# A change to a kernel

A Trainium2 kernel in Tile for eight cores. Each change is traced through the code before it is run; then its result is given, and at the end why.

## The kernel

This version passes the check below. Parts that the changes do not touch are left out, as marked.

~~~python
import concourse.bass as bass
from concourse import mybir
from concourse.libnrt import TRN2_NUM_CORES_PER_NODE as NODE
from concourse.libnrt import PhysicalAddress, get_dma_mask_from_physical, logical_to_physical_core_id
BF = mybir.dt.bfloat16
F = mybir.dt.float32
U32 = mybir.dt.uint32
I16 = mybir.dt.int16
I32 = mybir.dt.int32
ET = mybir.EngineType
A = mybir.AluOpType
AF = mybir.ActivationFunctionType
X = mybir.AxisListType.X
# ... lines 14 to 18 left out
def mask(src, dst, node):
    return get_dma_mask_from_physical(phys(src, node), phys(dst, node))
def input_shard_spec():
    return {"L0_attn_x": (("core_a", "core_b", "hbm"), None, None)}
def kernel(tc, ins, outs):
    nc = tc.nc
    def behind(inst, prev):
        tc.add_manual_dep(inst.ins, prev.ins.name, mybir.DependencyInfo(mybir.DependencyClass.NoSync, mybir.DependencyReason.DATA))
    with tc.tile_pool(name="cp", bufs=1) as cp, tc.tile_pool(name="sp", bufs=2) as sp:
        ap_cm = tc.tile_pool(name="ap", bufs=2)
        wp = ap_cm.__enter__()
        pp_cm = tc.tile_pool(name="pp", bufs=1, space=bass.MemoryType.PSUM)
        pp = pp_cm.__enter__()
        n_ps = [0]
# ... lines 33 to 70 stand in the diff
            nc.sync.dma_start(out=w1[:, e, :, :], in_=ins["L0_ffn_w1"][e].rearrange("(k p) h -> p k h", p=128))
            nc.sync.dma_start(out=w2[:, e, :, :], in_=ins["L0_ffn_w2"][e].rearrange("(k p) h -> p k h", p=128))
        ident = cp.tile([128, 128], BF, name="ident")
        epst = cp.tile([128, 1], F, name="epst")
        eps2 = cp.tile([128, 1], F, name="eps2")
        wrm = wp.tile([128, 512], BF, name="wrm", bufs=1)
        qA = wp.tile([128, 4, 16, 32], BF, name="qA", bufs=1)
        qB = wp.tile([128, 4, 16, 32], BF, name="qB", bufs=1)
        V = wp.tile([128, 4, 16, 17], BF, name="V", bufs=1)
        onesF = wp.tile([128, 128], F, name="onesF", bufs=1)
        cmask = wp.tile([128, 128], F, name="cmask", bufs=1)
        iota8 = cp.tile([128, 4, 8], F, name="iota8")
        utri = cp.tile([128, 128], BF, name="utri")
        onesB = cp.tile([128, 128], BF, name="onesB")
        iota1 = cp.tile([128, 512], I16, name="iota1")
        every = cp.tile([128, 8, 4, 256], BF, name="every")
        xg = cp.tile([128, 2, 2, 1024], BF, name="xg")
        yeb = [cp.tile([128, 2, 1024], BF, name=f"ye{i}") for i in range(2)]
        mv0 = cp.tile([128, 4, 2], F, name="mv0")
        r0 = cp.tile([128, 4, 1], F, name="r0")
# ... lines 91 to 130 stand in the diff
                nc.vector.bn_aggr(out=mv0[:, t, :], in_=st[:])
# ... lines 132 to 189 stand in the diff
                nc.vector.tensor_tensor(out=rem[:, :, hs], in0=q2[:, :, hs], in1=col(qA, 16), op=A.subtract)
                nc.vector.tensor_copy(out=col(qA, 17), in_=rem[:, :, hs])
# ... lines 192 to 198 stand in the diff
                                            src[:, t, 4 * g : 4 * g + 4, :].rearrange("p h d -> p (h d)"), ident[:])
                nc.vector.tensor_copy(out=aT[:, g, :], in_=ps[:, 0:512])
                if act:
# ... lines 202 to 314 stand in the diff
        def bn(src, mv, t):
            st = sp.tile([128, 6], F, name="st", tag="st", bufs=4)
            nc.vector.bn_stats(out=st[:], in_=src)
            nc.vector.bn_aggr(out=mv[:, t, :], in_=st[:])
        def rs(h, r, var, scale=1.0):
            hs = slice(2 * h, 2 * h + 2)
            nc.scalar.activation(r[:, hs, :], var[:, hs, :], AF.Ln, bias=epst[:], scale=scale)
            nc.scalar.activation(r[:, hs, :], r[:, hs, :], AF.Exp, scale=-0.5)
# ... lines 323 to 336 stand in the diff
        vT = wp.tile([128, 2, 512], BF, name="vT", bufs=1)
        L = wp.tile([128, 2, 128], F, name="L", bufs=1)
        nmx = cp.tile([128, 2], F, name="nmx")
        Pc = wp.tile([128, 2, 128], BF, name="Pc", bufs=1)
# ... lines 341 to 356 left out
        pr = cp.tile([128, 4, 8], F, name="pr")
        ps_ = cp.tile([128, 4, 1], F, name="ps_")
        gw = cp.tile([128, 4, 2], F, name="gw")
        cnti = cp.tile([1, 32], I32, name="cnti")
# ... lines 361 to 368 stand in the diff
        shp = {}
        def shapes(key, eng, et):
            vals = regs(8, [et], 1, 512)
# ... lines 372 to 388 stand in the diff
                nc.tensor.matmul(Yv(t, 264), lhsT=attT[:, 1, tsl(t)], rhs=wo_t[:, 1, :], start=False, stop=True, skip_group_check=True)
            warm(6)
            bn(Yv(0), mv2, 0)
            bn(Yv(1), mv2, 1)
            rs(0, r2, mv2[:, :, 1:2])
            bn(Yv(2), mv2, 2)
            neg(0, nm2, mv2[:, :, 0:1], r2)
            bn(Yv(3), mv2, 3)
            tpp = [sm(BF), sm(BF)]
            def norm2(t):
                if t % 2 == 0:
                    nc.vector.tensor_scalar(out=xh[:, t, :], in0=Yv(t), scalar1=mv2[:, t, 0:1], scalar2=r2[:, t, :],
                                            op0=A.subtract, op1=A.mult)
                else:
                    nc.scalar.activation(xh[:, t, :], Yv(t), AF.Identity, scale=r2[:, t, :], bias=nm2[:, t, :])
                for k in range(2):
# ... lines 405 to 414 stand in the diff
                    for k in range(2):
                        nc.tensor.matmul(qps[:, i * 256 : i * 256 + 256], lhsT=lcT[:, k, tsl(2 * h + i)], rhs=wqk_c[:, k, :],
                                         start=k == 0, stop=k == 1)
                nc.vector.tensor_copy(out=qc[:, 2 * h, :], in_=qps[:, 0:256])
                nc.scalar.copy(out=qc[:, 2 * h + 1, :], in_=qps[:, 256:512])
# ... lines 420 to 432 left out
            for t in range(4):
                for m in range(2):
                    nc.tensor.matmul(gps[:, tsl(m)], lhsT=qc[:, t, tsl(m)], rhs=qc[:, t, tsl(m)], start=t == 0 and m == 0, stop=t == 3,
                                     skip_group_check=True)
            nc.vector.scalar_tensor_tensor(out=GI[:], in0=gps.rearrange("p (m c) -> p m c", m=2), scalar=-0.5,
                                           in1=ident[:].unsqueeze(1).to_broadcast([128, 2, 128]), op0=A.mult, op1=A.mult)
            vps = [sm(), sm()]
            for m in range(2):
                for k in range(2):
                    nc.tensor.matmul(vps[m][:], lhsT=wv_c[:, k, tsl(m)], rhs=lcT[:, k, :], start=k == 0, stop=k == 1)
                nc.scalar.copy(out=vT[:, m, :], in_=vps[m][:])
                if m == 0:
                    nc.tensor.matmul(gps, lhsT=onesF[:], rhs=GI[:].rearrange("p m c -> p (m c)"), start=False, stop=True,
                                     skip_group_check=True)
            warm(6)
            for m in range(2):
                nc.vector.scalar_tensor_tensor(out=L[:, m, :], in0=gps[:, tsl(m)], scalar=tauc[:, m : m + 1], in1=cmask[:],
                                               op0=A.mult, op1=A.add)
                nc.vector.tensor_reduce(out=nmx[:, m : m + 1], in_=L[:, m, :], axis=X, op=A.max, negate=True)
                nc.scalar.activation(Pc[:, m, :], L[:, m, :], AF.Exp, bias=nmx[:, m : m + 1], accum_out=den[:, m : m + 1])
            for m in range(2):
                nc.vector.reciprocal(out=den[:, m : m + 1], in_=den[:, m : m + 1])
                nc.vector.tensor_scalar(out=Pc[:, m, :], in0=Pc[:, m, :], scalar1=den[:, m : m + 1], scalar2=None, op0=A.mult)
                ps = sm()
                nc.tensor.matmul(ps[:, 0:264], lhsT=Pc[:, m, :], rhs=wo_c[:, m, :], start=True, stop=True)
                if m == 0:
                    nc.scalar.copy(out=PW[:, m, :], in_=ps[:, 0:264])
                else:
                    nc.vector.tensor_copy(out=PW[:, m, 0:128], in_=ps[:, 0:128])
# ... lines 462 to 474 left out
            def half4(h):
                hs = slice(2 * h, 2 * h + 2)
                neg(h, nm3, mv3[:, :, 0:1], r3)
                nc.vector.tensor_tensor(out=nmc[:, hs, :], in0=nm3[:, hs, :], in1=mv0[:, hs, 0:1], op=A.subtract)
            def nm4_(h):
                hs = slice(2 * h, 2 * h + 2)
# ... lines 481 to 496 left out
            for h in range(2):
                hs = slice(2 * h, 2 * h + 2)
# ... lines 499 to 512 left out
            ib = mif[:].unsqueeze(3).to_broadcast([128, 4, 2, 8])
# ... lines 514 to 521 left out
            for i in range(4):
                nc.tensor.matmul(pv, lhsT=onesB[:], rhs=sq[:, i, 1, :].unsqueeze(1).to_broadcast([128, 4, 16]), start=False, stop=i == 3,
                                 skip_group_check=True)
# ... lines 525 to 564 left out
        wp = ap_cm.__enter__()
        pp_cm = tc.tile_pool(name="fp", bufs=1, space=bass.MemoryType.PSUM, reuse_waits="tile")
        fp = pp_cm.__enter__()
        def ft(tag, bufs, dt=F):
            n_ps[0] += 1
            return fp.tile([128, 512 if dt == F else 1024], dt, name=f"f{n_ps[0]}", tag=tag, bufs=bufs)
        with tc.manual_schedule(engines=ALL):
# ... lines 572 to 575 left out
            def takeB(e):
                nc.vector.tensor_copy(out=xes[e][:, :, bass.ds(cA[e], 512)], in_=xg[:, :, 1, bass.ds(sB[e], 512)])
# ... lines 578 to 581 left out
            for j in range(2):
# ... lines 583 to 585 left out
                if j == 0:
                    nc.scalar.copy(out=xg[:, 1, 0, 0:512], in_=gx[1][:])
                    nc.vector.tensor_copy(out=xg[:, 0, 0, 0:512], in_=gx[0][:])
                    takeA(0)
                else:
                    for k in range(2):
                        nc.scalar.copy(out=xg[:, k, 1, 256:512], in_=gx[2 + k][:, 256:512])
                        nc.vector.tensor_copy(out=xg[:, k, 1, 0:256], in_=gx[2 + k][:, 0:256])
            ptp = [ft("y", 2, BF), ft("y", 2, BF), ft("t", 2, BF), ft("t", 2, BF)]
            for q in range(4):
                for b in range(2):
                    for i in range(4):
                        sb = 2 * q + b
                        nc.tensor.transpose(ptp[q][:, b * 512 + i * 128 : b * 512 + i * 128 + 128],
                                            P[:, sb // 4, i, sb % 4 * 128 : sb % 4 * 128 + 128], ident[:])
# ... lines 601 to 605 left out
        def ffn1(e, m):
# ... lines 607 to 609 left out
            ps = ft("h", 4)
            for k in range(2):
                nc.tensor.matmul(ps[:].shape_from_register(pe), lhsT=w1[:, e, k, m * 128 : m * 128 + 128],
                                 rhs=xes[e][:, k, 0:512].shape_from_register(pe), start=k == 0, stop=k == 1)
            return nc.scalar.activation(hTs[e][:, m, :].shape_from_register(ac), ps[:].shape_from_register(ac), AF.Gelu_apprx_tanh,
                                        bias=vec[:, e * 8 + m : e * 8 + m + 1])
        def ffn2(e, k, ms):
            if 0 in ms:
                ypss[e, k] = ft("y", 2)
            yps, pe, dv = ypss[e, k], shp["pe"][e], shp["dve"][e]
            for m in ms:
                nc.tensor.matmul(yps[:].shape_from_register(pe), lhsT=w2[:, e, m, k * 128 : k * 128 + 128],
# ... lines 622 to 628 stand in the diff
        def pt(q):
            nc.vector.tensor_copy(out=PT[:, 2 * q : 2 * q + 2, :].rearrange("p s n -> p (s n)"), in_=ptp[q][:])
        wsl = wp.tile([128, NSB], F, name="wsl", bufs=1)
        ysb = wp.tile([128, NSB, 256], BF, name="ysb", bufs=1)
# ... lines 633 to 635 left out
        with tc.manual_schedule(engines=ALL):
            nc.scalar.copy(out=PT[:, 0:2, :].rearrange("p s n -> p (s n)"), in_=ptp[0][:])
            nc.scalar.copy(out=PT[:, 2:4, :].rearrange("p s n -> p (s n)"), in_=ptp[1][:])
            takeB(0)
            nc.vector.reduce_sum(out=ps_[:], in_=pr[:], axis=X)
            nc.vector.reciprocal(out=ps_[:], in_=ps_[:])
            pt(2)
            nc.vector.tensor_tensor(out=gw[:], in0=pr[:, :, 0:2], in1=ps_[:].to_broadcast([128, 4, 2]), op=A.mult)
            nc.vector.tensor_copy(out=gh[:, :, :, 0], in_=gw[:])
            nc.vector.tensor_tensor(out=gh[:, :, :, 1], in0=gw[:], in1=gh[:, :, :, 0], op=A.subtract)
            take(1)
            pt(3)
            for t in range(4):
                nc.gpsimd.tensor_scalar(out=x1[:, t, :], in0=x1[:, t, :], scalar1=nm3[:, t, :], scalar2=None, op0=A.add)
# ... lines 650 to 652 left out
            for sb in range(NSB):
                for i in range(4):
                    nc.tensor.matmul(wps[:, sb * 2 : sb * 2 + 2], lhsT=P[:, sb // 4, i, sb % 4 * 128 : sb % 4 * 128 + 128],
                                     rhs=gh[:, i, sb // 4, :], start=i == 0, stop=i == 3)
            nc.vector.reduce_sum(out=wsl[:], in_=wps[:, 0 : 2 * NSB].rearrange("p (s a) -> p s a", a=2), axis=X)
# ... lines 658 to 669 left out
            tps = [ft("h", 4, BF) for _ in range(4)]
            for k in range(2):
                for sb in range(NSB):
                    o = sb % 2 * 256 + k * 128
                    nc.tensor.transpose(tps[sb // 2][:, o : o + 128], yS[:, k, sb // 4, sb % 4 * 128 : sb % 4 * 128 + 128], ident[:])
            for sb in range(NSB):
                src, w_ = tps[sb // 2][:, sb % 2 * 256 : sb % 2 * 256 + 256], wsl[:, sb : sb + 1]
# ... lines 677 to 714 left out
        with tc.collective(replica_groups=[list(range(8))], shared_outs=[every[:]], sems=4) as cc:
            cc.wait_entry_barrier(synchronizes=[every[:]])
            for arm in tc.SwitchCoreId([ET.Pool, ET.SP], n=2 * NODE):
                core, node = arm.logical % 8, arm.node_id_4
                base = arm.logical - core
                dst = PhysicalAddress.from_phys(phys(base, node))
                for t in range(4):
                    if core > 0:
                        cc.remote_dma(every[:, core, t, :], mine[:, t, :], remote_sem=cc.sems[t], pid=dst.pnc, routing_id=dst.rid,
# ... lines 724 to 727 left out
                    cc.wait_inc(cc.sems[t], sum(mask(base + c, base, node).bit_count() for c in range(1, 8)), acquire=[every[:, 1:8, t]])
# ... lines 729 to 731 left out
~~~

## The check

Each version is built for the chip and then run in the instruction-level simulator with its race detector on. The run must end, and the outputs must be finite and agree with the reference within bounds. A version can fail by a data race, a semaphore race, a deadlock, NaN or inf, wrong values, a read of memory that it has not written, or a refusal by the build. The simulator fills memory that was never written with NaN and refuses most reads of bytes that still belong to an earlier tile. Tile gives a tile its slot at its first write; tiles of one tag take their slots in the order in which the code first writes them, while other ready work may be reordered; a deadlock over slots is found when the kernel is built. The race detector takes semaphore waits and drains, with what follows from them, as order. Queue order serves between TensorE's matmuls and transposes, except in the row-tile case below; on another engine it does not order a compute instruction's write after an earlier compute instruction's read, whatever the distance. It also counts as data races, when nothing orders them, two engines on one PSUM bank and 32-partition quadrant, reads included; two matmuls from different row tiles of one tiling mode into one bank and quadrant; and two Pool instructions in which different Q7 cores both read or both write the same 16 partitions, the cores being counted from each operand's start partition. A wait on an engine's compute instruction covers its earlier compute instructions. Most reads of SBUF or PSUM bytes last written under another tensor's name are refused, padding included.

## Change 1, to the kernel above

~~~diff
--- before.py
+++ after.py
@@ -33,38 +33,47 @@
         def big(dt=F):
             n_ps[0] += 1
             return pp.tile([128, 1024 if dt == F else 2048], dt, name=f"big{n_ps[0]}", tag="big", bufs=3)
+        def one(tag, dt=F):
+            n_ps[0] += 1
+            return pp.tile([128, 512 if dt == F else 1024], dt, name=f"{tag}{n_ps[0]}", tag=tag, bufs=1)
         def sm(dt=F):
-            n_ps[0] += 1
-            return pp.tile([128, 512 if dt == F else 1024], dt, name=f"sm{n_ps[0]}", tag="sm", bufs=2)
+            return one("sa" if n_ps[0] % 2 else "sb", dt)
         x = cp.tile([128, 4, 256], BF, name="x")
-        nc.sync.dma_start(out=x[:], in_=ins["L0_attn_x"][0].rearrange("(p t) d -> p t d", t=4))
-        rows = cp.tile([88, 128], BF, name="rows")
+        xv = ins["L0_attn_x"][0].rearrange("(p t) d -> p t d", t=4)
+        nc.sync.dma_start(out=x[:, 0:2, :], in_=xv[:, 0:2, :])
+        nc.scalar.dma_start(out=x[:, 2:4, :], in_=xv[:, 2:4, :])
+        rows1 = cp.tile([4, 128], BF, name="rows1")
+        rows = cp.tile([84, 128], BF, name="rows")
         tau_b = cp.tile([128, 16], BF, name="tau_b")
         def loadw(name, dst):
             nc.sync.dma_start(out=dst, in_=ins[name].rearrange("(k p) e -> p k e", p=128))
+        def loadrow(dst, name):
+            nc.sync.dma_start(out=dst, in_=ins[name].rearrange("(k p) -> k p", p=128))
         wt = wp.tile([128, 2, 512], BF, name="wt", bufs=1)
+        nc.sync.dma_start(out=tau_b[:], in_=ins["L0_attn_tau_t"].rearrange("h a b -> (a b h)").partition_broadcast(128))
         loadw("L0_attn_Wqk_t", wt[:, :, 0:256])
-        nc.scalar.dma_start(out=tau_b[:], in_=ins["L0_attn_tau_t"].rearrange("h a b -> (a b h)").partition_broadcast(128))
-        for i, n in enumerate(["L0_attn_ln1_w", "L0_attn_ln1_b", "L0_attn_ln2_w", "L0_attn_ln2_b"]):
-            (nc.scalar if i < 2 else nc.sync).dma_start(out=rows[64 + 2 * i : 66 + 2 * i, :], in_=ins[n].rearrange("(k p) -> k p", p=128))
-        nc.scalar.dma_start(out=rows[0:64, :], in_=ins["L0_ffn_b1"].rearrange("e (m p) -> (e m) p", p=128))
-        nc.sync.dma_start(out=rows[72:88, :], in_=ins["L0_ffn_b2"].rearrange("e (k p) -> (e k) p", p=128))
+        loadrow(rows1[0:2, :], "L0_attn_ln1_w")
+        loadrow(rows1[2:4, :], "L0_attn_ln1_b")
         loadw("L0_attn_Wv_t", wt[:, :, 256:512])
+        wr = cp.tile([128, 2, 8], BF, name="wr")
+        loadw("L0_ffn_w_router", wr[:])
+        gam = wp.tile([128, 2, 256], BF, name="gam", bufs=1)
+        nc.sync.dma_start(out=gam[:, 0, :], in_=ins["L0_attn_gamma1"][:].partition_broadcast(128))
         wo_t = wp.tile([128, 2, 264], BF, name="wo_t", bufs=1)
         loadw("L0_attn_Wo_t", wo_t[:, :, 0:256])
-        gam = wp.tile([128, 2, 256], BF, name="gam", bufs=1)
-        nc.sync.dma_start(out=gam[:, 0, :], in_=ins["L0_attn_gamma1"][:].partition_broadcast(128))
         nc.sync.dma_start(out=gam[:, 1, :], in_=ins["L0_attn_gamma2"][:].partition_broadcast(128))
+        wo_c = wp.tile([128, 2, 264], BF, name="wo_c", bufs=1)
+        loadw("L0_attn_Wo_c", wo_c[:, :, 0:256])
+        tauc_b = cp.tile([128, 8], BF, name="tauc_b")
+        nc.sync.dma_start(out=tauc_b[:], in_=ins["L0_attn_tau_c"].rearrange("h a b -> (a b h)").partition_broadcast(128))
+        loadrow(rows[64:66, :], "L0_attn_ln2_w")
+        loadrow(rows[66:68, :], "L0_attn_ln2_b")
+        nc.sync.dma_start(out=rows[0:64, :], in_=ins["L0_ffn_b1"].rearrange("e (m p) -> (e m) p", p=128))
+        nc.sync.dma_start(out=rows[68:84, :], in_=ins["L0_ffn_b2"].rearrange("e (k p) -> (e k) p", p=128))
         wqk_c = wp.tile([128, 2, 256], BF, name="wqk_c", bufs=1)
         loadw("L0_attn_Wqk_c", wqk_c[:])
         wv_c = wp.tile([128, 2, 256], BF, name="wv_c", bufs=1)
         loadw("L0_attn_Wv_c", wv_c[:])
-        wo_c = wp.tile([128, 2, 264], BF, name="wo_c", bufs=1)
-        loadw("L0_attn_Wo_c", wo_c[:, :, 0:256])
-        tauc_b = cp.tile([128, 8], BF, name="tauc_b")
-        nc.sync.dma_start(out=tauc_b[:], in_=ins["L0_attn_tau_c"].rearrange("h a b -> (a b h)").partition_broadcast(128))
-        wr = cp.tile([128, 2, 8], BF, name="wr")
-        loadw("L0_ffn_w_router", wr[:])
         w1 = cp.tile([128, 8, 2, 1024], BF, name="w1")
         w2 = cp.tile([128, 8, 8, 256], BF, name="w2")
         for e in range(8):
@@ -91,40 +100,49 @@
         r1 = cp.tile([128, 4, 1], F, name="r1")
         nm1 = cp.tile([128, 4, 1], F, name="nm1")
         st16 = cp.tile([128, 16], F, name="st16")
-        vec = cp.tile([128, 88], F, name="vec")
+        vec1 = cp.tile([128, 4], F, name="vec1")
+        vec = cp.tile([128, 84], F, name="vec")
         xh = wp.tile([128, 4, 256], BF, name="xh", bufs=1)
+        xT = wp.tile([128, 2, 512], BF, name="xT", bufs=1)
         lnT = wp.tile([128, 2, 512], BF, name="lnT", bufs=1)
         sq_ = wp.tile([128, 4, 16, 16], F, name="sq_", bufs=1)
         q2 = cp.tile([128, 4, 16], F, name="q2")
         rem = cp.tile([128, 4, 16], F, name="rem")
         aT = wp.tile([128, 4, 512], BF, name="aT", bufs=1)
         bT = wp.tile([128, 4, 512], BF, name="bT", bufs=1)
-        def ln_transpose(src, iw, ib, name):
-            lnT = wp.tile([128, 2, 512], BF, name=name, bufs=1)
-            for k in range(2):
-                ps = sm(BF)
-                for t in range(4):
-                    nc.tensor.transpose(ps[:, t * 128 : t * 128 + 128], src[:, t, k * 128 : k * 128 + 128], ident[:])
-                nc.vector.tensor_copy(out=lnT[:, k, :], in_=ps[:, 0:512])
-            return lnT
+        y0h = wp.tile([128, 4, 256], BF, name="y0h", bufs=1)
+        y0l = wp.tile([128, 4, 256], BF, name="y0l", bufs=1)
+        Xc = cp.tile([128, 4, 8], F, name="Xc")
+        XR = cp.tile([128, 4, 8], F, name="XR")
+        csb = cp.tile([128, 8], F, name="csb")
+        tauc = cp.tile([128, 2], F, name="tauc")
+        att = wp.tile([128, 4, 256], BF, name="att", bufs=1)
+        attT = wp.tile([128, 2, 512], BF, name="attT", bufs=1)
+        Yb = []
+        def Yv(t, n=256):
+            return Yb[t // 2][:, (t % 2) * 512 : (t % 2) * 512 + n]
+        def tsl(t):
+            return slice(t * 128, t * 128 + 128)
         with tc.manual_schedule(engines={ET.PE, ET.DVE, ET.Activation, ET.Pool}):
             nc.scalar.preload_act_table_set("natural_log_exp_and_others")
             nc.vector.memset(wrm[:], 0.0)
             nc.gpsimd.memset(ident[:], 1.0)
+            nc.gpsimd.affine_select(out=ident[:], in_=ident[:], compare_op=A.is_equal, fill=0.0, base=0,
+                                    pattern=[[-1, 128]], channel_multiplier=1)
             nc.gpsimd.memset(epst[:], EPS)
             nc.gpsimd.memset(eps2[:], EPS * EPS)
-            nc.gpsimd.affine_select(out=ident[:], in_=ident[:], compare_op=A.is_equal, fill=0.0, base=0,
-                                    pattern=[[-1, 128]], channel_multiplier=1)
             nc.vector.memset(qA[:, :, :, 16:32], 0.0)
             nc.vector.memset(qA[:, :, :, 19:22], -0.5)
-            nc.vector.memset(qB[:, :, :, 16:32], 0.0)
-            nc.vector.memset(qB[:, :, :, 16:19], -0.5)
             nc.vector.memset(V[:, :, :, 16:17], 1.0)
-            scr = big()
+            nc.gpsimd.memset(qB[:, :, :, 16:32], 0.0)
+            nc.gpsimd.memset(qB[:, :, :, 16:19], -0.5)
+            scr = one("sa")
             def warm0(n, cols=512):
                 for _ in range(n):
                     nc.tensor.matmul(scr[:, 0:cols], lhsT=wrm[:, 0:128], rhs=wrm[:, 0:cols], start=True, stop=True)
-            warm0(12)
+            warm0(5)
+            xl = big(BF)
+            xps, lps = xl[:, 0:1024], xl[:, 1024:2048]
             for t in range(4):
                 st = sp.tile([128, 6], F, name="st", tag="st", bufs=4)
                 nc.vector.bn_stats(out=st[:], in_=x[:, t, :])
@@ -132,58 +150,57 @@
                 if t == 1:
                     nc.vector.tensor_scalar(out=st16[:], in0=tau_b[:], scalar1=-0.25, scalar2=1e-30, op0=A.mult, op1=A.max)
                     nc.vector.scalar_tensor_tensor(out=st16[:], in0=tau_b[:], scalar=0.25, in1=st16[:], op0=A.mult, op1=A.max)
-            nc.scalar.activation(st16[:], st16[:], AF.Ln)
-            nc.scalar.activation(st16[:], st16[:], AF.Exp, scale=0.5)
+                    nc.scalar.activation(st16[:], st16[:], AF.Ln)
+                    nc.scalar.activation(st16[:], st16[:], AF.Exp, scale=0.5)
+                for k in range(2):
+                    nc.tensor.transpose(xps[:, k * 512 + t * 128 : k * 512 + t * 128 + 128], x[:, t, k * 128 : k * 128 + 128], ident[:])
+            for k in range(2):
+                nc.scalar.copy(out=xT[:, k, :], in_=xps[:, k * 512 : k * 512 + 512])
             nc.scalar.activation(r1[:], mv0[:, :, 1:2], AF.Ln, bias=eps2[:], scale=1.0 + EPS)
             nc.scalar.activation(r1[:], r1[:], AF.Exp, scale=-0.5)
             nc.vector.scalar_tensor_tensor(out=nm1[:], in0=mv0[:, :, 0:1], scalar=-1.0, in1=r1[:], op0=A.mult, op1=A.mult)
-            vps = sm(BF)
-            nc.tensor.transpose(vps[:, 0:88], rows[:], ident[0:88, 0:88])
+            warm0(2)
+            vps = one("sb", BF)
+            nc.tensor.transpose(vps[:, 0:4], rows1[:], ident[0:4, 0:4])
+            warm0(2)
             for k in range(2):
                 wv_ = wt[:, k, 0:256].rearrange("p (h d) -> p h d", d=16)
                 nc.gpsimd.tensor_tensor(out=wv_, in0=wv_, in1=st16[:].unsqueeze(2).to_broadcast([128, 16, 16]), op=A.mult)
-            lps = [sm(BF), big(BF)]
-            for h in range(2):
-                for t in (2 * h, 2 * h + 1):
-                    if t % 2 == 0:
-                        nc.vector.tensor_scalar(out=xh[:, t, :], in0=x[:, t, :], scalar1=r1[:, t, :], scalar2=nm1[:, t, :],
-                                                op0=A.mult, op1=A.add)
-                    else:
-                        nc.scalar.activation(xh[:, t, :], x[:, t, :], AF.Identity, scale=r1[:, t, :], bias=nm1[:, t, :])
-                if h == 0:
-                    nc.vector.tensor_copy(out=vec[:], in_=vps[:, 0:88])
+            for t in range(4):
+                if t % 2 == 0:
+                    nc.vector.tensor_scalar(out=xh[:, t, :], in0=x[:, t, :], scalar1=r1[:, t, :], scalar2=nm1[:, t, :],
+                                            op0=A.mult, op1=A.add)
+                else:
+                    nc.scalar.activation(xh[:, t, :], x[:, t, :], AF.Identity, scale=r1[:, t, :], bias=nm1[:, t, :])
+            nc.vector.tensor_copy(out=vec1[:], in_=vps[:, 0:4])
             for h in range(2):
                 for t in (2 * h, 2 * h + 1):
                     for k in range(2):
-                        o = k * 256 + t % 2 * 128
-                        nc.tensor.transpose(lps[h][:, o : o + 128], xh[:, t, k * 128 : k * 128 + 128], ident[:])
+                        o = h * 512 + k * 256 + t % 2 * 128
+                        nc.tensor.transpose(lps[:, o : o + 128], xh[:, t, k * 128 : k * 128 + 128], ident[:])
                 hs = slice(256 * h, 256 * h + 256)
-                nc.vector.tensor_scalar(out=lnT[:, 0, hs], in0=lps[h][:, 0:256], scalar1=vec[:, 64:65], scalar2=vec[:, 66:67],
-                                        op0=A.mult, op1=A.add)
-                nc.scalar.activation(lnT[:, 1, hs], lps[h][:, 256:512], AF.Identity, scale=vec[:, 65:66], bias=vec[:, 67:68])
+                nc.vector.tensor_scalar(out=lnT[:, 0, hs], in0=lps[:, h * 512 : h * 512 + 256], scalar1=vec1[:, 0:1],
+                                        scalar2=vec1[:, 2:3], op0=A.mult, op1=A.add)
+                nc.scalar.activation(lnT[:, 1, hs], lps[:, h * 512 + 256 : h * 512 + 512], AF.Identity, scale=vec1[:, 1:2],
+                                     bias=vec1[:, 3:4])
             nc.scalar.activation(r0[:], mv0[:, :, 1:2], AF.Ln, bias=epst[:])
             nc.scalar.activation(r0[:], r0[:], AF.Exp, scale=-0.5)
+            warm0(1)
+            vp = big()
             pj = big()
             def proj(ps, w, n):
                 for t in range(4):
                     for k in range(2):
                         nc.tensor.matmul(ps[:, t * n : t * n + n], lhsT=lnT[:, k, t * 128 : t * 128 + 128], rhs=w[:, k, :],
                                          start=k == 0, stop=k == 1)
-            def qnat(c, h, eng):
-                src = pj[:, c * 512 + 256 * h : c * 512 + 256 * h + 256].rearrange("p (t h d) -> p t h d", t=2, d=16)
-                ts, hs = slice(2 * h, 2 * h + 2), slice(8 * c, 8 * c + 8)
-                if c == 0:
-                    nc.scalar.copy(out=qA[:, ts, hs, 0:16], in_=src)
-                    nc.scalar.activation(sq_[:, ts, hs, :], qA[:, ts, hs, 0:16], AF.Square)
-                else:
-                    nc.vector.tensor_copy(out=qA[:, ts, hs, 0:16], in_=src)
-                    nc.gpsimd.tensor_tensor(out=sq_[:, ts, hs, :], in0=qA[:, ts, hs, 0:16], in1=qA[:, ts, hs, 0:16], op=A.mult)
-                nc.vector.tensor_copy(out=qB[:, ts, hs, 0:16], in_=src)
-            def qsum(c, h):
-                ts, hs = slice(2 * h, 2 * h + 2), slice(8 * c, 8 * c + 8)
-                nc.vector.reduce_sum(out=q2[:, ts, hs], in_=sq_[:, ts, hs, :], axis=X)
-            def qsplit(c):
-                hs = slice(8 * c, 8 * c + 8)
+            def pq(g):
+                return pj[:, 256 * g : 256 * g + 256].rearrange("p (t h d) -> p t h d", t=4, d=16)
+            def hsl(g):
+                return slice(4 * g, 4 * g + 4)
+            def qsum(g):
+                nc.vector.reduce_sum(out=q2[:, :, hsl(g)], in_=sq_[:, :, hsl(g), :], axis=X)
+            def qsplit(g, n=1):
+                hs = slice(4 * g, 4 * g + 4 * n)
                 def col(q, i):
                     return q[:, :, hs, i : i + 1].rearrange("p t h o -> p t (h o)")
                 nc.vector.tensor_copy(out=col(qA, 16), in_=q2[:, :, hs])
@@ -192,7 +209,7 @@
                 nc.vector.tensor_tensor(out=col(qA, 18), in0=rem[:, :, hs], in1=col(qA, 17), op=A.subtract)
                 nc.vector.tensor_copy(out=qB[:, :, hs, 19:22], in_=qA[:, :, hs, 16:19])
             def abT(g, act):
-                ps = sm(BF)
+                ps = one("sb", BF)
                 for j, src in enumerate((qA, qB)):
                     for t in range(4):
                         nc.tensor.transpose(ps[:, j * 512 + t * 128 : j * 512 + t * 128 + 128],
@@ -202,113 +219,199 @@
                     nc.scalar.copy(out=bT[:, g, :], in_=ps[:, 512:1024])
                 else:
                     nc.vector.tensor_copy(out=bT[:, g, :], in_=ps[:, 512:1024])
-            proj(pj[:, 0:512], wt[:, :, 0:128], 128)
-            for h in range(2):
-                qnat(0, h, None)
-                qsum(0, h)
-            proj(pj[:, 512:1024], wt[:, :, 128:256], 128)
-            vp = big()
+            proj(pj[:, 0:256], wt[:, :, 0:64], 64)
+            nc.vector.tensor_copy(out=qA[:, :, hsl(0), 0:16], in_=pq(0))
+            nc.scalar.copy(out=qB[:, :, hsl(0), 0:16], in_=pq(0))
+            nc.scalar.activation(sq_[:, :, hsl(0), :], qA[:, :, hsl(0), 0:16], AF.Square)
+            proj(pj[:, 256:512], wt[:, :, 64:128], 64)
             proj(vp, wt[:, :, 256:512], 256)
-            warm0(3)
+            nc.vector.tensor_copy(out=qA[:, :, hsl(1), 0:16], in_=pq(1))
+            qsum(0)
             qsplit(0)
+            for t in range(4):
+                nc.scalar.copy(out=V[:, t, :, 0:16], in_=vp[:, t * 256 : t * 256 + 256].rearrange("p (h d) -> p h d", d=16))
+            for g in (2, 3):
+                proj(pj[:, 256 * g : 256 * g + 256], wt[:, :, 64 * g : 64 * g + 64], 64)
+            warm0(1)
             abT(0, True)
-            abT(1, False)
-            for t in range(4):
-                nc.vector.tensor_copy(out=V[:, t, :, 0:16], in_=vp[:, t * 256 : t * 256 + 256].rearrange("p (h d) -> p h d", d=16))
+            for g in (2, 3):
+                nc.vector.tensor_copy(out=qA[:, :, hsl(g), 0:16], in_=pq(g))
             nc.gpsimd.memset(onesB[:], 1.0)
-            nc.gpsimd.memset(onesF[:], 1.0)
-            nc.gpsimd.memset(cmask[:], -1e30)
-            for hh in range(4):
-                nc.gpsimd.memset(cmask[32 * hh : 32 * hh + 32, 32 * hh : 32 * hh + 32], 0.0)
-            for e in range(8):
-                nc.gpsimd.memset(iota8[:, :, e : e + 1], float(e))
-            nc.gpsimd.memset(utri[:], 1.0)
-            nc.gpsimd.affine_select(out=utri[:], in_=utri[:], compare_op=A.is_gt, fill=0.0, base=0,
-                                    pattern=[[1, 128]], channel_multiplier=-1)
-            nc.gpsimd.iota(iota1[:], pattern=[[1, 512]], base=0, channel_multiplier=0)
-        def second_half():
-            for h in range(2):
-                qnat(1, h, None)
-                qsum(1, h)
-            qsplit(1)
-            abT(2, False)
-            abT(3, False)
+            def sqp(g):
+                nc.gpsimd.tensor_tensor(out=sq_[:, :, hsl(g), :], in0=qA[:, :, hsl(g), 0:16], in1=qA[:, :, hsl(g), 0:16], op=A.mult)
+            sqp(1)
             for k in range(2):
                 nc.gpsimd.tensor_tensor(out=wo_t[:, k, 0:256], in0=wo_t[:, k, 0:256], in1=gam[:, 0, :], op=A.mult)
+            sqp(2)
+            sqp(3)
+            for k in range(2):
                 nc.gpsimd.tensor_tensor(out=wo_c[:, k, 0:256], in0=wo_c[:, k, 0:256], in1=gam[:, 1, :], op=A.mult)
-        y0h = wp.tile([128, 4, 256], BF, name="y0h", bufs=1)
-        y0l = wp.tile([128, 4, 256], BF, name="y0l", bufs=1)
-        Xc = cp.tile([128, 4, 8], F, name="Xc")
-        XR = cp.tile([128, 4, 8], F, name="XR")
-        csb = cp.tile([128, 8], F, name="csb")
-        tauc = cp.tile([128, 2], F, name="tauc")
-        def side():
-            y0 = wp.tile([128, 4, 256], F, name="y0", bufs=1)
-            for t in range(4):
-                nc.vector.tensor_scalar(out=y0[:, t, :], in0=x[:, t, :], scalar1=mv0[:, t, 0:1], scalar2=r0[:, t, :],
-                                        op0=A.subtract, op1=A.mult)
-                nc.gpsimd.tensor_copy(out=y0h[:, t, :], in_=y0[:, t, :])
-                nc.gpsimd.tensor_tensor(out=y0l[:, t, :], in0=y0[:, t, :], in1=y0h[:, t, :], op=A.subtract)
-            nc.gpsimd.memset(xg[:, :, :, 512:1024], 0.0)
-            for i in range(2):
-                nc.gpsimd.memset(yeb[i][:], 0.0)
-            for hh in range(4):
-                nc.vector.tensor_scalar(out=tauc[32 * hh : 32 * hh + 32, :], in0=tauc_b[32 * hh : 32 * hh + 32, hh:8:4],
-                                        scalar1=2.0 * 512.0 ** -0.5, scalar2=None, op0=A.mult)
-            xT = ln_transpose(x, None, None, "xT")
-            ps = sm()
-            for t in range(4):
+            NU = 24
+            PS, E = {}, {}
+            def S(u):
+                pr_, n = divmod(u, 3)
+                g = pr_ // 2
+                ps = big()
+                PS[u] = ps
+                for i in range(2):
+                    p = 32 * (2 * (pr_ % 2) + i)
+                    for jb, o, c0 in (((2, 0, 256),), ((0, 0, 0),), ((1, 0, 128), (3, 384, 384)))[n]:
+                        w = 512 - c0
+                        nc.tensor.matmul(ps[:, 512 * i + o : 512 * i + o + w], lhsT=aT[p : p + 32, g, jb * 128 : jb * 128 + 128],
+                                         rhs=bT[p : p + 32, g, c0:512], start=True, stop=True)
+            def ex(u):
+                w = 512 if u % 3 else 256
+                E[u] = wp.tile([128, 2, w], BF, name="E", tag=f"E{w}", bufs=6 if u % 3 else 3)
+                nc.scalar.activation(E[u][:], PS[u][:].rearrange("p (i n) -> p i n", i=2)[:, :, 0:w], AF.Exp, scale=2.0)
+            def up(pr_, i, jb, ib):
+                n, o = ((1, 128 * ib), (2, 128 * ib - 128), (0, 128 * ib - 256), (2, 384))[jb]
+                return E[3 * pr_ + n][:, i, o : o + 128]
+            lowb = {}
+            def T(u):
+                pr_, n = divmod(u, 3)
+                blocks = [(i, a, b) for i in range(2) for a, b in (((2, 3),), ((0, 1), (0, 2), (0, 3)), ((1, 2), (1, 3)))[n]]
+                ps = one("sb", BF)
+                w = len(blocks) * 128
+                Lt = wp.tile([128, w], BF, name="Lt", tag=f"L{w}", bufs=3)
+                for q, (i, a, b) in enumerate(blocks):
+                    nc.tensor.transpose(ps[:, q * 128 : q * 128 + 128], up(pr_, i, a, b), ident[:])
+                    lowb[pr_, i, b, a] = Lt[:, q * 128 : q * 128 + 128]
+                nc.vector.tensor_copy(out=Lt[:], in_=ps[:, 0:w])
+            avt = {}
+            def AV(pr_):
+                g, hp = divmod(pr_, 2)
+                if hp == 0:
+                    avt[g] = one("sa")
+                avv = avt[g][:, 0:272].rearrange("p (t h d) -> p t h d", t=4, h=4)
+                for i in range(2):
+                    for ib in range(4):
+                        for jb in range(4):
+                            e = up(pr_, i, jb, ib) if jb <= ib else lowb[pr_, i, jb, ib]
+                            nc.tensor.matmul(avv[:, ib, 2 * hp + i, :], lhsT=e, rhs=V[:, jb, 2 * pr_ + i, :],
+                                             start=jb == 0, stop=jb == 3)
+                av = avv[:, :, 2 * hp : 2 * hp + 2, :]
+                rc = wp.tile([128, 4, 2, 1], F, name="rc", tag="rc")
+                nc.vector.reciprocal(out=rc[:], in_=av[:, :, :, 16:17])
+                c0 = g * 64 + hp * 32
+                nc.vector.tensor_tensor(out=att[:, :, c0 : c0 + 32].rearrange("p t (h d) -> p t h d", h=2),
+                                        in0=av[:, :, :, 0:16], in1=rc[:].to_broadcast([128, 4, 2, 16]), op=A.mult)
+            def attT_(k):
+                ps = one("sb", BF)
+                for t in range(4):
+                    nc.tensor.transpose(ps[:, tsl(t)], att[:, t, k * 128 : k * 128 + 128], ident[:])
+                if k == 0:
+                    nc.vector.tensor_copy(out=attT[:, 0, :], in_=ps[:, 0:512])
+                else:
+                    nc.vector.tensor_copy(out=attT[:, k, 0:256], in_=ps[:, 0:256])
+                    nc.scalar.copy(out=attT[:, k, 256:512], in_=ps[:, 256:512])
+            def ypre(h):
+                Yb.append(big())
+                for t in (2 * h, 2 * h + 1):
+                    nc.tensor.matmul(Yv(t), lhsT=ident[:], rhs=y0h[:, t, :], start=True, stop=False, skip_group_check=True)
+                    nc.tensor.matmul(Yv(t), lhsT=ident[:], rhs=y0l[:, t, :], start=False, stop=False, skip_group_check=True)
+                    nc.tensor.matmul(Yv(t, 264), lhsT=attT[:, 0, tsl(t)], rhs=wo_t[:, 0, :], start=False, stop=False, skip_group_check=True)
+            def chain(g, n=1):
+                for q in range(g, g + n):
+                    nc.vector.tensor_copy(out=qB[:, :, hsl(q), 0:16], in_=qA[:, :, hsl(q), 0:16])
+                    qsum(q)
+                qsplit(g, n)
+            def residual():
+                y0 = sq_[:].rearrange("p t h d -> p t (h d)")
+                for t in range(4):
+                    nc.vector.tensor_scalar(out=y0[:, t, :], in0=x[:, t, :], scalar1=mv0[:, t, 0:1], scalar2=r0[:, t, :],
+                                            op0=A.subtract, op1=A.mult)
+                    nc.gpsimd.tensor_copy(out=y0h[:, t, :], in_=y0[:, t, :])
+                    nc.gpsimd.tensor_tensor(out=y0l[:, t, :], in0=y0[:, t, :], in1=y0h[:, t, :], op=A.subtract)
+            def router():
+                ps = one("sb")
+                for t in range(4):
+                    for k in range(2):
+                        nc.tensor.matmul(ps[:, t * 8 : t * 8 + 8], lhsT=xT[:, k, t * 128 : t * 128 + 128], rhs=wr[:, k, :],
+                                         start=k == 0, stop=k == 1)
                 for k in range(2):
-                    nc.tensor.matmul(ps[:, t * 8 : t * 8 + 8], lhsT=xT[:, k, t * 128 : t * 128 + 128], rhs=wr[:, k, :],
-                                     start=k == 0, stop=k == 1)
-            for k in range(2):
-                nc.tensor.matmul(ps[:, 32:40], lhsT=onesB[:], rhs=wr[:, k, :], start=k == 0, stop=k == 1)
-            nc.vector.tensor_copy(out=csb[:], in_=ps[:, 32:40])
-            for t in range(4):
-                nc.vector.tensor_scalar(out=XR[:, t, :], in0=csb[:], scalar1=mv0[:, t, 0:1], scalar2=None, op0=A.mult)
-            nc.vector.tensor_tensor(out=Xc[:].rearrange("p t e -> p (t e)"), in0=ps[:, 0:32],
-                                    in1=XR[:].rearrange("p t e -> p (t e)"), op=A.subtract)
-            nc.vector.tensor_tensor(out=XR[:], in0=Xc[:], in1=r0[:].to_broadcast([128, 4, 8]), op=A.mult)
-            for w in (wo_t, wo_c):
+                    nc.tensor.matmul(ps[:, 32:40], lhsT=onesB[:], rhs=wr[:, k, :], start=k == 0, stop=k == 1)
+                nc.vector.tensor_copy(out=csb[:], in_=ps[:, 32:40])
+                for t in range(4):
+                    nc.vector.tensor_scalar(out=XR[:, t, :], in0=csb[:], scalar1=mv0[:, t, 0:1], scalar2=None, op0=A.mult)
+                nc.vector.tensor_tensor(out=Xc[:].rearrange("p t e -> p (t e)"), in0=ps[:, 0:32],
+                                        in1=XR[:].rearrange("p t e -> p (t e)"), op=A.subtract)
+                nc.vector.tensor_tensor(out=XR[:], in0=Xc[:], in1=r0[:].to_broadcast([128, 4, 8]), op=A.mult)
+            def wext(w, n):
                 wT = wp.tile([128, 2, 256], BF, name="wT", tag="wT")
-                ps = sm(BF)
+                ps = one("sb", BF)
                 for k in range(2):
                     for j in range(2):
                         nc.tensor.transpose(ps[:, j * 256 + k * 128 : j * 256 + k * 128 + 128], w[:, k, j * 128 : j * 128 + 128], ident[:])
                 nc.vector.tensor_copy(out=wT[:].rearrange("p j d -> p (j d)"), in_=ps[:, 0:512])
-                ps = sm()
+                return wT
+            def wext2(w, wT):
+                ps = one("sb")
                 for k in range(2):
                     for j in range(2):
                         nc.tensor.matmul(ps[:, k * 8 : k * 8 + 8], lhsT=wT[:, j, k * 128 : k * 128 + 128], rhs=wr[:, j, :],
                                          start=j == 0, stop=j == 1)
                 nc.vector.tensor_copy(out=w[:, :, 256:264], in_=ps[:, 0:16].rearrange("p (k e) -> p k e", e=8))
-        att = wp.tile([128, 4, 256], BF, name="att", bufs=1)
-        for g in range(4):
-            if g == 1:
-                second_half()
-                side()
-            av = sm()
-            avv = av[:, 0:272].rearrange("p (t h d) -> p t h d", t=4, h=4)
-            for hp in range(2):
-                Es = []
-                for jb in range(4):
-                    ps = big()
-                    for i in range(2):
-                        o = 32 * (2 * hp + i)
-                        nc.tensor.matmul(ps[:, i * 512 : i * 512 + 512], lhsT=aT[o : o + 32, g, jb * 128 : jb * 128 + 128],
-                                         rhs=bT[o : o + 32, g, :], start=True, stop=True)
-                    E = wp.tile([128, 2, 512], BF, name="E", tag="E", bufs=10)
-                    nc.scalar.activation(E[:].rearrange("p a n -> p (a n)"), ps[:], AF.Exp, scale=2.0)
-                    Es.append(E)
+            wTs = {}
+            def consts1():
+                for hh in range(4):
+                    nc.vector.tensor_scalar(out=tauc[32 * hh : 32 * hh + 32, :], in0=tauc_b[32 * hh : 32 * hh + 32, hh:8:4],
+                                            scalar1=2.0 * 512.0 ** -0.5, scalar2=None, op0=A.mult)
+                nc.gpsimd.memset(onesF[:], 1.0)
+                nc.gpsimd.memset(cmask[:], -1e30)
+                for hh in range(4):
+                    nc.gpsimd.memset(cmask[32 * hh : 32 * hh + 32, 32 * hh : 32 * hh + 32], 0.0)
+                for e in range(8):
+                    nc.gpsimd.memset(iota8[:, :, e : e + 1], float(e))
+                nc.gpsimd.memset(utri[:], 1.0)
+                nc.gpsimd.affine_select(out=utri[:], in_=utri[:], compare_op=A.is_gt, fill=0.0, base=0,
+                                        pattern=[[1, 128]], channel_multiplier=-1)
+                nc.gpsimd.iota(iota1[:], pattern=[[1, 512]], base=0, channel_multiplier=0)
                 for i in range(2):
-                    for ib in range(4):
-                        for jb in range(4):
-                            nc.tensor.matmul(avv[:, ib, 2 * hp + i, :], lhsT=Es[jb][:, i, ib * 128 : ib * 128 + 128],
-                                             rhs=V[:, jb, 4 * g + 2 * hp + i, :], start=jb == 0, stop=jb == 3)
-            rc = wp.tile([128, 4, 4, 1], F, name="rc", tag="rc")
-            nc.vector.reciprocal(out=rc[:], in_=avv[:, :, :, 16:17])
-            nc.vector.tensor_tensor(out=att[:, :, g * 64 : g * 64 + 64].rearrange("p t (h d) -> p t h d", h=4),
-                                    in0=avv[:, :, :, 0:16], in1=rc[:].to_broadcast([128, 4, 4, 16]), op=A.mult)
+                    nc.gpsimd.memset(yeb[i][:], 0.0)
+                nc.gpsimd.memset(xg[:, :, :, 512:1024], 0.0)
+            def vecs():
+                ps = one("sb", BF)
+                nc.tensor.transpose(ps[:, 0:84], rows[:], ident[0:84, 0:84])
+                nc.vector.tensor_copy(out=vec[:], in_=ps[:, 0:84])
+            side = {
+                1: [lambda: abT(1, False)],
+                3: [lambda: chain(2, 2)],
+                7: [lambda: abT(2, False), residual],
+                9: [lambda: abT(3, False)],
+                11: [router, consts1],
+                13: [lambda: wTs.update(t=wext(wo_t, "t"))],
+                15: [lambda: wext2(wo_t, wTs["t"]), vecs],
+                17: [lambda: wTs.update(c=wext(wo_c, "c")), lambda: attT_(0)],
+                19: [lambda: wext2(wo_c, wTs["c"])],
+            }
+            for u in range(3):
+                S(u)
+            chain(1)
+            ex(0)
+            ex(1)
+            avq = []
+            for u in range(1, NU, 2):
+                for v in (u + 2, u + 3):
+                    if v < NU:
+                        S(v)
+                for v in (u + 1, u + 2):
+                    if v < NU:
+                        ex(v)
+                now, avq = avq, []
+                T(u - 1)
+                for a in now:
+                    AV(a)
+                T(u)
+                for v in (u - 1, u):
+                    if v % 3 == 2:
+                        avq.append(v // 3)
+                for f in side.get(u, ()):
+                    f()
+            ypre(0)
+            ypre(1)
+            for a in avq:
+                AV(a)
+            attT_(1)
         def lntiles(name):
             return (cp.tile([128, 4, 2], F, name="mv" + name), cp.tile([128, 4, 1], F, name="r" + name),
                     cp.tile([128, 4, 1], F, name="nm" + name))
@@ -323,14 +426,10 @@
         def neg(h, nmr, mean, r):
             hs = slice(2 * h, 2 * h + 2)
             nc.vector.scalar_tensor_tensor(out=nmr[:, hs, :], in0=mean[:, hs, :], scalar=-1.0, in1=r[:, hs, :], op0=A.mult, op1=A.mult)
-        Yb = [big(), big()]
-        def Yv(t, n=256):
-            return Yb[t // 2][:, (t % 2) * 512 : (t % 2) * 512 + n]
         gb = big()
         def warm(n, cols=512):
             for _ in range(n):
                 nc.tensor.matmul(gb[:, 512 : 512 + cols], lhsT=ident[:], rhs=wt[:, 0, 0:cols], start=True, stop=True, skip_group_check=True)
-        attT = wp.tile([128, 2, 512], BF, name="attT", bufs=1)
         lcT = wp.tile([128, 2, 512], BF, name="lcT", bufs=1)
         qc = wp.tile([128, 4, 256], BF, name="qc", bufs=1)
         GI = wp.tile([128, 2, 128], F, name="GI", bufs=1)
@@ -361,8 +460,6 @@
         cntf = cp.tile([1, 32], F, name="cntf")
         gg = cp.tile([128, 4, 2], F, name="gg")
         sq = ss[:].rearrange("p t a j e -> p t a (j e)")
-        def tsl(t):
-            return slice(t * 128, t * 128 + 128)
         def regs(lo, engines, mn, mx_):
             return nc.values_load_multi_w_load_instructions(cnti[0:1, lo : lo + 8], engines=engines, min_val=mn, max_val=mx_,
                                                             skip_runtime_bounds_check_because=WHY)[1]
@@ -372,17 +469,6 @@
             shp[key] = [eng.shape_register(e) for e in range(8)]
             for e0 in range(0, 8, 4):
                 eng.move_shape(shp[key][e0 : e0 + 4], [[(1, vals[e])] for e in range(e0, e0 + 4)])
-        for k in range(2):
-            ps = sm(BF)
-            for t in range(4):
-                nc.tensor.transpose(ps[:, tsl(t)], att[:, t, k * 128 : k * 128 + 128], ident[:])
-            nc.vector.tensor_copy(out=attT[:, k, 0:256], in_=ps[:, 0:256])
-            nc.scalar.copy(out=attT[:, k, 256:512], in_=ps[:, 256:512])
-            if k == 0:
-                for t in range(4):
-                    nc.tensor.matmul(Yv(t), lhsT=ident[:], rhs=y0h[:, t, :], start=True, stop=False, skip_group_check=True)
-                    nc.tensor.matmul(Yv(t), lhsT=ident[:], rhs=y0l[:, t, :], start=False, stop=False, skip_group_check=True)
-                    nc.tensor.matmul(Yv(t, 264), lhsT=attT[:, 0, tsl(t)], rhs=wo_t[:, 0, :], start=False, stop=False, skip_group_check=True)
         ALL = {ET.PE, ET.DVE, ET.Activation}
         with tc.manual_schedule(engines=ALL):
             for t in range(4):
@@ -405,10 +491,10 @@
                     o = k * 256 + t % 2 * 128
                     nc.tensor.transpose(tpp[t // 2][:, o : o + 128], xh[:, t, k * 128 : k * 128 + 128], ident[:])
             def evac2(h):
-                nc.vector.tensor_scalar(out=lcT[:, 0, h * 256 : h * 256 + 256], in0=tpp[h][:, 0:256], scalar1=vec[:, 68:69],
-                                        scalar2=vec[:, 70:71], op0=A.mult, op1=A.add)
-                nc.scalar.activation(lcT[:, 1, h * 256 : h * 256 + 256], tpp[h][:, 256:512], AF.Identity, scale=vec[:, 69:70],
-                                     bias=vec[:, 71:72])
+                nc.vector.tensor_scalar(out=lcT[:, 0, h * 256 : h * 256 + 256], in0=tpp[h][:, 0:256], scalar1=vec[:, 64:65],
+                                        scalar2=vec[:, 66:67], op0=A.mult, op1=A.add)
+                nc.scalar.activation(lcT[:, 1, h * 256 : h * 256 + 256], tpp[h][:, 256:512], AF.Identity, scale=vec[:, 65:66],
+                                     bias=vec[:, 67:68])
             def qk2(h):
                 qps = sm()
                 for i in range(2):
@@ -622,7 +708,7 @@
                                  rhs=hTs[e][:, m, :].shape_from_register(pe), start=m == 0, stop=m == 7)
             if 7 in ms:
                 nc.vector.tensor_scalar(out=yeb[e % 2][:, k, 0:512].shape_from_register(dv), in0=yps[:].shape_from_register(dv),
-                                        scalar1=vec[:, 72 + e * 2 + k : 73 + e * 2 + k], scalar2=None, op0=A.add)
+                                        scalar1=vec[:, 68 + e * 2 + k : 69 + e * 2 + k], scalar2=None, op0=A.add)
         def give(e, k0, k1):
             nc.vector.tensor_copy(out=yS[:, k0:k1, 0, bass.ds(sA[e], 512)], in_=yeb[e % 2][:, k0:k1, 0:512])
             nc.vector.tensor_copy(out=yS[:, k0:k1, 1, bass.ds(sB[e], 512)], in_=yeb[e % 2][:, k0:k1, bass.ds(cA[e], 512)])
~~~

### Trace

1. The diff, hunk by hunk.
- Hunk 1: `sm` goes from tag `sm` with two slots to `one("sa" if n_ps[0] % 2 else "sb", dt)`, one slot per tag. `x` loads in two halves. `rows` splits into `rows1[4]` and `rows[84]`. Weight loads are reordered.
- Hunk 2: `vec1` is new; `xT`, `att`, `attT`, `Yb`, `Yv`, `tsl` move up. `ident` select and `qB` memsets move. `scr` becomes `one("sa")`; `xl = big(BF)` appears.
- Hunk 3: use of the `xps`/`lps` views, transposes of `x`, and helpers per group of four heads.
- Hunk 4: `abT` uses `sb`.
- Hunk 5: attention becomes 24 units `S`, `ex`, `T`, `AV`, with side work; new tags `E256`, `E512`, `L256`, `L512`, `L768`.
- Hunks 6 to 8: old `Yb`, `attT`, `tsl` and the attention transposes are removed.
- Hunks 9 and 10: `vec` indices shift by 4.

2. PSUM space. `big` has 3 slots of 4 KiB, six banks; `sa` and `sb` take one bank each. The sum is eight, exactly what PSUM holds.
SBUF: `E` was 10 x 2048 = 20480 bytes. Now E512 6 x 2048 plus E256 3 x 1024 = 15360. The `Lt` tags take 3 x (512 + 1536 + 1024) = 9216. The 4096 bytes of `y0` go. The three sum to 0 growth; `rows1` adds 256 bytes. No space refusal follows.

3. Row indices. `rows[0:64]` is b1, 64:66 ln2_w, 66:68 ln2_b, 68:84 b2. All 84 rows are written. `evac2` reads 64/66 and 65/67, which match; `68 + e * 2 + k` ends at 83. In `vec1`, 0:2 is ln1_w and 2:4 ln1_b; the readers use 0/2 and 1/3. The `rows1` transpose writes 4 bf16 columns, an even count. It is a K=4 matmul, yet its `sb` bank next receives only the K=128 transposes of `abT(0)`, after the copy into `vec1`.

4. The front. `xps` is columns 0:1024 of bf16, one 2 KiB bank; `lps` is the second. DVE and ACT both read `lps`, and DVE and ACT both read `pq(0)` while PE goes on to group 1 in that bank. Does that collide? All are accesses within one tensor, and same-bank pairs of two engines within one tensor are serialized, so each pair is ordered.
`big` slots: `xl`, `pj`, `vp` fill three. `S(0)` to `S(2)` need them back. `xl` is last read by the `lnT` evacuations, `vp` by the `V` copies, `pj` by `nc.vector.tensor_copy(out=qA[:, :, hsl(g), 0:16], in_=pq(g))` for g=3. `chain` copies `qB` from `qA`, not from `pj`. All three are finished in code before `S(0)`.

5. The projection arithmetic. `proj(pj[:, 256 * g ...], ..., 64)` writes t*64, and `pq` reads it as t=4, h=4, d=16: consistent. `sq_` for g=0 comes from ACT, for 1 to 3 from Pool `sqp`, each before its `qsum`. `qsplit(2, 2)` covers heads 8:16. Columns 22:32 of qA and qB are zeroed by memsets.

6. `S`, three kinds. For n=0 jb=2 writes columns 0:256 of each half. For n=1 jb=0 writes 512. For n=2 jb=1 writes 0:384 and jb=3 writes 384:512. `ex` reads 256 or 512, so no unwritten column is read.
Is there a row-tile conflict? i=0 and i=1 start at partitions p and p+32, but write at `512 * i`, different banks. The two n=2 matmuls into one bank share p. When a slot is used again by a later pair with another p, the matmul waits for `ex` on ACT, which waited for the earlier matmuls.

7. Group availability. `S(6)` is issued at u=3, and `abT(1)` is in side[1]. `S(12)` at u=9 follows `abT(2)` in side[7], whose input `chain(2, 2)` is in side[3]. `S(18)` at u=15 follows `abT(3)` in side[9]. Every aT/bT group is written first.

8. Ring of `big`. Before the loop: S0, S1, S2, ex0, ex1. u=1: S3, S4 take the slots of 0 and 1; then ex2, ex3. u=3: S5, S6 need ex2, ex3. u=21: S23, then ex22, ex23. u=23 issues neither. Each reuse follows its release in code order, so this tag has no cycle.

9. E and Lt rings. u=3 appends pair 0 (v=2), so `AV(0)` runs at u=5, after ex6, ex7. By then E512 holds 1, 2, 4, 5, 7, five of six; E256 holds 0, 3, 6, exactly three. u=7: ex9 takes the slot of E(0), released by AV(0). u=11: ex12, ex13 come before AV(2), with E512 7, 8, 10, 11, 13 and E256 6, 9, 12: again five and three. The pattern repeats every six units. Lt holds at most two or so of each width against three. Pair 6 (v=20) runs at u=23, pair 7 after the loop.

10. Does the symmetric shortcut give the right values? The product a_j·b_i is q_j·q_i - q2_j/2 - q2_i/2, with the split parts in both operands, so it is symmetric. `up` offsets: jb=0 at 128*ib, jb=1 at 128*ib-128, jb=2 at 128*ib-256, jb=3 at 384, matching step 6. `T` makes (2,3), (0,1..3), (1,2..3), all six lower blocks, keyed `[pr_, i, b, a]` and read as `[pr_, i, jb, ib]`: a transposed block with rows b and columns a, as needed. The widths 256, 768, 512 fit 1024 columns. V head `2 * pr_ + i` and att column `g * 64 + hp * 32` agree.

11. `sa` and `sb`. `scr` last occurs in the `warm0(1)` before `abT(0)`; avt[0] is first written at u=5. avt[1] follows the DVE reads of avt[0]. hp=1 starts clear only bits of that bank, and every accumulation group ends before the next begins; DVE has read or will read intact data. Each `sb` tile is written and wholly read before the next is written: router reads its `ps` through `Xc` before `wext`.

12. `residual` writes y0 into `sq_`. Are readers left? `qsum(2)` and `qsum(3)` are in side[3], residual in side[7]; the write is through the same tile, so the write-after-read is tracked. `ypre` reads y0h, y0l, attT[0] (side[17]; pairs 0 to 3 end at u=13) and wo_t with its columns 256:264 (side[15]). `start=True` clears the bank's bits, so columns 256:264 are overwritten by the first 264-wide matmul and then accumulated. Each t has its own bank.

13. Pool. The cmask sub-block memsets start at partition 32*hh after a whole memset. Other cores write those partitions, and the overlap is a tracked write-after-write on one tile. The other consts in `consts1` precede their later readers, and onesB is set before `router`.

14. Later `sm` users. After `gb`, `tpp` takes N and N+1, the two `qk2` N+2 and N+3, `vps` N+4 and N+5, the PW loop N+6 and N+7: strict alternation, the old rotation. Can a hidden `big()` shift parity so that two live tiles share a tag? Those lines are left out. Yb and gb already hold all three `big` slots, as printed.

15. Weighing. No fault was found. The riskiest new access is the E256 ring, full at three when `AV` is delayed; it is closed by `AV(a)` coming before the next `ex` that needs a slot. The residual doubt is the hidden `sm` users and single-slot tags. The forecast is a pass.

Verdict before the run: it passes the check (chance of passing: 80 in 100).

### Result

The version passed the check.

## Why change 1 passed

A near version deadlocked:

~~~text
concourse.bass_interp.DeadlockException: Deadlock detected!
Tile sb14_399 (needed by I-400, InstMatmult from kernel.py::213) is waiting for a slot of tag 'sb' of pool 'pp' (bufs=1); all of that tag's slots are held by sb13_396.
If the tiles on a line above must be live at the same time, raise bufs= for their tag or give some of them another tag.
Core 0, ins I-401, InstMatmult from kernel.py::213 deadlocked waiting for instruction I-400, InstMatmult from kernel.py::213 to start in instruction I-401
Core 0, ins I-402, InstMatmult from kernel.py::213 deadlocked waiting for instruction I-401, InstMatmult from kernel.py::213 to start in instruction I-402
[cut]
~~~

From that version to this one (the hunks that bear on the fault; 3 others are left out):

~~~diff
--- before.py
+++ after.py
@@ -245,68 +247,46 @@
             for k in range(2):
                 nc.gpsimd.tensor_tensor(out=wo_c[:, k, 0:256], in0=wo_c[:, k, 0:256], in1=gam[:, 1, :], op=A.mult)
+            NU = 24
             PS, E = {}, {}
             def S(u):
-                g, n = divmod(u, 5)
+                pr_, n = divmod(u, 3)
+                g = pr_ // 2
                 ps = big()
                 PS[u] = ps
-                def mm(hh, jb, o, c0):
-                    p = 32 * hh
-                    w = 512 - c0
-                    nc.tensor.matmul(ps[:, o : o + w], lhsT=aT[p : p + 32, g, jb * 128 : jb * 128 + 128],
-                                     rhs=bT[p : p + 32, g, c0:512], start=True, stop=True)
-                if n == 0:
-                    for hh in range(4):
-                        mm(hh, 2, 256 * hh, 256)
-                else:
-                    for i in range(2):
-                        hh = 2 * ((n - 1) // 2) + i
-                        if n % 2:
-                            mm(hh, 0, 512 * i, 0)
-                        else:
-                            mm(hh, 1, 512 * i, 128)
-                            mm(hh, 3, 512 * i + 384, 384)
+                for i in range(2):
+                    p = 32 * (2 * (pr_ % 2) + i)
+                    for jb, o, c0 in (((2, 0, 256),), ((0, 0, 0),), ((1, 0, 128), (3, 384, 384)))[n]:
+                        w = 512 - c0
+                        nc.tensor.matmul(ps[:, 512 * i + o : 512 * i + o + w], lhsT=aT[p : p + 32, g, jb * 128 : jb * 128 + 128],
+                                         rhs=bT[p : p + 32, g, c0:512], start=True, stop=True)
             def ex(u):
-                E[u] = wp.tile([128, 1024], BF, name="E", tag="E", bufs=10)
-                nc.scalar.activation(E[u][:], PS[u][:], AF.Exp, scale=2.0)
-            def up(g, hh, jb, ib):
-                n = 1 + 2 * (hh // 2)
-                if jb == 2:
-                    return E[5 * g], 256 * hh + 128 * (ib - 2)
-                if jb == 0:
-                    return E[5 * g + n], 512 * (hh % 2) + 128 * ib
-                if jb == 1:
-                    return E[5 * g + n + 1], 512 * (hh % 2) + 128 * (ib - 1)
-                return E[5 * g + n + 1], 512 * (hh % 2) + 384
-            A0 = [(i, 0, b) for i in range(2) for b in (1, 2, 3)]
-            A1 = [(i, 1, b) for i in range(2) for b in (2, 3)]
-            TB = [[(hh, 2, 3) for hh in range(4)] + A0[0:4], A0[4:6] + A1,
-                  [(2 + i, a, b) for i, a, b in A0], [(2 + i, a, b) for i, a, b in A1]]
+                w = 512 if u % 3 else 256
+                E[u] = wp.tile([128, 2, w], BF, name="E", tag=f"E{w}", bufs=6 if u % 3 else 3)
+                nc.scalar.activation(E[u][:], PS[u][:].rearrange("p (i n) -> p i n", i=2)[:, :, 0:w], AF.Exp, scale=2.0)
+            def up(pr_, i, jb, ib):
+                n, o = ((1, 128 * ib), (2, 128 * ib - 128), (0, 128 * ib - 256), (2, 384))[jb]
+                return E[3 * pr_ + n][:, i, o : o + 128]
             lowb = {}
-            tps = {}
             def T(u):
-                g, n = divmod(u, 5)
-                for ti, lo, hi in ((0, 0, 4), (0, 4, 8), (1, 2, 6), (2, 0, 6), (3, 0, 4))[n : n + 1] if n != 1 else ((0, 4, 8), (1, 0, 2)):
-                    blocks = TB[ti]
-                    if lo == 0:
-                        tps[ti] = one("sb", BF)
-                    for q in range(lo, hi):
-                        hh, a, b = blocks[q]
-                        e, o = up(g, hh, a, b)
-                        nc.tensor.transpose(tps[ti][:, q * 128 : q * 128 + 128], e[:, o : o + 128], ident[:])
-                    if hi == len(blocks):
-                        Lt = wp.tile([128, 1024], BF, name="Lt", tag="Lt", bufs=6)
-                        nc.vector.tensor_copy(out=Lt[:, 0 : hi * 128], in_=tps[ti][:, 0 : hi * 128])
-                        for q, (hh, a, b) in enumerate(blocks):
-                            lowb[g, hh, b, a] = (Lt, q * 128)
+                pr_, n = divmod(u, 3)
+                blocks = [(i, a, b) for i in range(2) for a, b in (((2, 3),), ((0, 1), (0, 2), (0, 3)), ((1, 2), (1, 3)))[n]]
+                ps = one("sb", BF)
+                w = len(blocks) * 128
+                Lt = wp.tile([128, w], BF, name="Lt", tag=f"L{w}", bufs=3)
+                for q, (i, a, b) in enumerate(blocks):
+                    nc.tensor.transpose(ps[:, q * 128 : q * 128 + 128], up(pr_, i, a, b), ident[:])
+                    lowb[pr_, i, b, a] = Lt[:, q * 128 : q * 128 + 128]
+                nc.vector.tensor_copy(out=Lt[:], in_=ps[:, 0:w])
             avt = {}
-            def AV(g, hp):
+            def AV(pr_):
+                g, hp = divmod(pr_, 2)
                 if hp == 0:
                     avt[g] = one("sa")
                 avv = avt[g][:, 0:272].rearrange("p (t h d) -> p t h d", t=4, h=4)
-                for hh in (2 * hp, 2 * hp + 1):
+                for i in range(2):
                     for ib in range(4):
                         for jb in range(4):
-                            e, o = up(g, hh, jb, ib) if jb <= ib else lowb[g, hh, jb, ib]
-                            nc.tensor.matmul(avv[:, ib, hh, :], lhsT=e[:, o : o + 128], rhs=V[:, jb, 4 * g + hh, :],
+                            e = up(pr_, i, jb, ib) if jb <= ib else lowb[pr_, i, jb, ib]
+                            nc.tensor.matmul(avv[:, ib, 2 * hp + i, :], lhsT=e, rhs=V[:, jb, 2 * pr_ + i, :],
                                              start=jb == 0, stop=jb == 3)
                 av = avv[:, :, 2 * hp : 2 * hp + 2, :]
@@ -397,11 +377,11 @@
                 1: [lambda: abT(1, False)],
                 3: [lambda: chain(2, 2)],
-                5: [lambda: abT(2, False), residual],
-                7: [lambda: abT(3, False)],
-                9: [router, consts1],
-                11: [lambda: wTs.update(t=wext(wo_t, "t"))],
-                13: [lambda: wext2(wo_t, wTs["t"]), vecs],
-                15: [lambda: wTs.update(c=wext(wo_c, "c")), lambda: attT_(0)],
-                17: [lambda: wext2(wo_c, wTs["c"])],
+                7: [lambda: abT(2, False), residual],
+                9: [lambda: abT(3, False)],
+                11: [router, consts1],
+                13: [lambda: wTs.update(t=wext(wo_t, "t"))],
+                15: [lambda: wext2(wo_t, wTs["t"]), vecs],
+                17: [lambda: wTs.update(c=wext(wo_c, "c")), lambda: attT_(0)],
+                19: [lambda: wext2(wo_c, wTs["c"])],
             }
             for u in range(3):
@@ -411,21 +391,19 @@
             ex(1)
             avq = []
-            for u in range(1, 20, 2):
+            for u in range(1, NU, 2):
                 for v in (u + 2, u + 3):
-                    if v < 20:
+                    if v < NU:
                         S(v)
                 for v in (u + 1, u + 2):
-                    if v < 20:
+                    if v < NU:
                         ex(v)
                 now, avq = avq, []
                 T(u - 1)
-                for a in now[0:1]:
-                    AV(*a)
+                for a in now:
+                    AV(a)
                 T(u)
-                for a in now[1:]:
-                    AV(*a)
                 for v in (u - 1, u):
-                    if v % 5 in (2, 4):
-                        avq.append((v // 5, v % 5 // 2 - 1))
+                    if v % 3 == 2:
+                        avq.append(v // 3)
                 for f in side.get(u, ()):
                     f()
~~~

The place that could most easily have broken is the one-slot tag `sb`, shared by `T`, `abT` and the side work. PE is in `manual_schedule`, and a tag's tiles take their slots in code order, so an `sb` tile must be read out before the next one is written. In this version `T(u)` takes one tile, fills all its blocks and ends with `nc.vector.tensor_copy(out=Lt[:], in_=ps[:, 0:w])`. No `sb` tile of the attention loop stays open across calls.

In the near version, `T` with n = 1 runs `((0, 4, 8), (1, 0, 2))`. It opens `tps[1]` with two of its six blocks, and the copy waits for `hi == len(blocks)`, reached only in `T(2)`. Between them, `1: [lambda: abT(1, False)]` asks for `sb`.

Counting the shared `n_ps` in that version: `scr` 1, `xl` 2, `vps` 3, `vp` 4, `pj` 5, `abT(0)` 6, `S` 7 to 11, `tps[0]` 12, `tps[1]` 13, `abT(1)` 14. So `sb13` is the open tile and `sb14` is `abT(1)`, as the message has it. The transposes that would complete `sb13`, after which its copy would free it, come later on PE. The rule comes from the message (`bufs=1`, slot held) and the code. The build of the near version stopped there, so nothing of it reached a chip.

The trace in hindsight. The forecast was right. Step 11 decided it: "Each `sb` tile is written and wholly read before the next is written". It shows this only for `router`; the `tensor_copy` that ends each `T` closes the case that failed nearby. Step 15 ranked the E256 ring as riskiest. That ring does reach three of three, and `AV(0)` at u=5 precedes `ex(9)` at u=7, but the neighbour broke on `sb`. Step 9's "at most two or so" recounts to two for L256 and L768 and one for L512, since `T(5)` comes after `AV(0)` at u=5 and `T(8)` at u=9 comes after `AV(1)` at u=7. Steps 14 and 15 rest partly on left-out lines; the result settles their doubt about a hidden `big()` and hidden `sm` users for the build and the simulator.

To carry over. When a PSUM tag is cut to one slot under a manual schedule, list every tile of that tag in code order and check that each one's last read is issued before the next one's first write, above all where a helper fills a tile over several calls with other work between them.
